# First raw-Bass version of the LoRA recommendation layer: split-precision f32r base matmul, clamped last-row correction by matmul, compacted gather of in-range table rows, and an overflow path

A Trainium2 kernel in raw Bass, reviewed for correctness before it was run.

## The reference

~~~python
import numpy as np
import jax
import jax.numpy as jnp
def _softmax(x, axis=-1):
    return jax.nn.softmax(x, axis=axis)
def _gelu(x):
    return jax.nn.gelu(x, approximate=True)
def _silu(x):
    return jax.nn.silu(x)
def _sigmoid(x):
    return jax.nn.sigmoid(x)
def _layernorm(x, axis=-1, eps=1e-05):
    m = jnp.mean(x, axis=axis, keepdims=True)
    v = jnp.var(x, axis=axis, keepdims=True)
    return (x - m) / jnp.sqrt(v + eps)
def _scatter_add(tgt, idx, src, axis=0):
    return tgt.at[idx].add(src)
def _segment_sum(src, seg, n):
    return jax.ops.segment_sum(src, seg, n)
kernel_name = 'mk_rec_standalone_d1_rec_r8_4a066f'
def setup_inputs(seed: int=0):
    np.random.seed(seed)
    _w = jnp.asarray
    def _rec_inputs():
        import jax
        import jax.numpy as jnp
        _rk = jax.random.key(seed)
        r_x = -0.000292821 + 1.00034 * jax.random.normal(jax.random.fold_in(_rk, 1), (2048, 1024), jnp.float32)
        r_user_indices = jax.random.randint(jax.random.fold_in(_rk, 2), (2048,), 1, 9999, jnp.int32)
        r_item_indices = jax.random.randint(jax.random.fold_in(_rk, 3), (2048,), 2, 9994, jnp.int32)
        return (r_x, r_user_indices, r_item_indices)
    r_x, r_user_indices, r_item_indices = _rec_inputs()
    def _L0_rec_setup():
        import jax, jax.numpy as jnp
        import numpy as np
        IN_F = 1024
        OUT_F = 1024
        R = 16
        NUM_USERS = 1250
        NUM_ITEMS = 1250
        BATCH = 512
        SCALING = 32.0 / 16.0
        key = jax.random.key(seed)
        ks = jax.random.split(key, 9)
        return {'x': jax.random.normal(ks[0], (BATCH, IN_F), dtype=jnp.float32), 'user_indices': jax.random.randint(ks[1], (BATCH,), 0, NUM_USERS, dtype=jnp.int32), 'item_indices': jax.random.randint(ks[2], (BATCH,), 0, NUM_ITEMS, dtype=jnp.int32), 'W_base': jax.random.normal(ks[3], (OUT_F, IN_F), dtype=jnp.float32) * 0.02, 'b_base': jax.random.normal(ks[4], (OUT_F,), dtype=jnp.float32) * 0.02, 'A': jax.random.normal(ks[5], (R, IN_F), dtype=jnp.float32) * 0.02, 'B_user': jax.random.normal(ks[6], (NUM_USERS, OUT_F, R), dtype=jnp.float32) * 0.02, 'B_item': jax.random.normal(ks[7], (NUM_ITEMS, OUT_F, R), dtype=jnp.float32) * 0.02, 'W_common': jax.random.normal(ks[8], (OUT_F, R), dtype=jnp.float32) * 0.02}
    _L0_rec_all = _L0_rec_setup()
    _L0_rec_in = {k: v for k, v in _L0_rec_all.items() if k in ('W_base', 'b_base', 'A', 'B_user', 'B_item', 'W_common')}
    del _L0_rec_all
    return {'r_x': r_x, 'r_user_indices': r_user_indices, 'r_item_indices': r_item_indices, 'L0_rec_W_base': _L0_rec_in['W_base'], 'L0_rec_b_base': _L0_rec_in['b_base'], 'L0_rec_A': _L0_rec_in['A'], 'L0_rec_B_user': _L0_rec_in['B_user'], 'L0_rec_B_item': _L0_rec_in['B_item'], 'L0_rec_W_common': _L0_rec_in['W_common']}
def reference(r_x, r_user_indices, r_item_indices, L0_rec_W_base, L0_rec_b_base, L0_rec_A, L0_rec_B_user, L0_rec_B_item, L0_rec_W_common):
    import jax
    import jax.numpy as jnp
    def _L0_rec_ref(x, user_indices, item_indices, W_base, b_base, A, B_user, B_item, W_common):
        import jax, jax.numpy as jnp
        import numpy as np
        IN_F = 1024
        OUT_F = 1024
        R = 16
        NUM_USERS = 1250
        NUM_ITEMS = 1250
        BATCH = 512
        SCALING = 32.0 / 16.0
        base = x @ W_base.T + b_base
        a = x @ A.T
        Bu = B_user[user_indices]
        Bi = B_item[item_indices]
        user_part = jnp.einsum('bor,br->bo', Bu, a)
        item_part = jnp.einsum('bor,br->bo', Bi, a)
        common_part = a @ W_common.T
        return base + SCALING * (user_part + item_part + common_part)
    y = _L0_rec_ref(r_x, r_user_indices, r_item_indices, L0_rec_W_base, L0_rec_b_base, L0_rec_A, L0_rec_B_user, L0_rec_B_item, L0_rec_W_common)
    return y
_drawn_inputs = setup_inputs
def setup_inputs(seed=0):
    import zlib
    import numpy as np
    out = dict(_drawn_inputs(seed))
    spreads = {}
    factors = {}
    for name, (base, spread) in spreads.items():
        noise = np.random.default_rng([zlib.crc32(name.encode()), seed]).standard_normal(out[name].shape)
        drawn = base * np.exp(spread * noise) if base else spread * noise
        out[name] = jnp.asarray(drawn.astype(out[name].dtype))
    for name, factor in factors.items():
        out[name] = (out[name] * factor).astype(out[name].dtype)
    return out
~~~

## The kernel

A first version; none has passed the check yet.

The kernel computes `x @ W.T + b` plus twice the user, item and common low-rank terms for 2048 samples in groups of three tiles. Each fp32 operand is split into an f32r high and low part, so that three fast matmuls stand in for one fp32 product. Out-of-range indices clamp to the last table row, so that row's contribution goes through a masked matmul. The few in-range entries of a group are packed by a one-hot matmul into at most 128 slots, gathered in chunks, multiplied on the Vector engine and scattered back by a selection matmul. A runtime branch handles any group with more than 128 in-range entries.

~~~python
from contextlib import ExitStack
import concourse.bass as bass
from concourse import mybir
P = 128
BATCH, IN_F, OUT_F, R = 2048, 1024, 1024, 16
ROWS = 1250
TABLES = 2
KC = IN_F // P
HALVES = OUT_F // 512
TILES = BATCH // P
GT = 3
GROUPS = -(-TILES // GT)
GS = GT * P
COLS = TILES * TABLES
GC = GT * TABLES
RB = 2
CHUNKS = R // RB
CHUNK = RB * OUT_F
SLOTS = 3
WSLOTS = 3
XH = KC // 2
ABSENT = float(1 << 16)
TABLE_CHUNKS = TABLES * ROWS * CHUNKS
NL = 3 * TABLES * R
NB = 2
NC = 3 * R
INFO = 2 + 2 * R
def tiles_of(g):
    return range(g * GT, min((g + 1) * GT, TILES))
def samples_of(g):
    return len(tiles_of(g)) * P
def rec_kernel(nc, idx, x_t, w_t, a_t, bias, common_t, table, out):
    f32, f32r, i32 = mybir.dt.float32, mybir.dt.float32r, mybir.dt.int32
    ALU, ACT, AX = mybir.AluOpType, mybir.ActivationFunctionType, mybir.AxisListType
    table_chunks = table.rearrange("n (c k) -> (n c) k", c=CHUNKS)
    ctx = ExitStack()
    with ctx:
        def sb(name, shape, dt=f32):
            return ctx.enter_context(nc.sbuf_tensor(name, shape, dt))
        def pb(name, shape):
            return ctx.enter_context(nc.psum_tensor(name, shape, f32))
        def sem(name):
            return ctx.enter_context(nc.semaphore(name))
        w_hi = sb("w_hi", [P, KC, OUT_F], f32r)
        w_lo = sb("w_lo", [P, KC, OUT_F], f32r)
        x_raw = sb("x_raw", [P, 2, XH * GS])
        x_hi = sb("x_hi", [P, 2, KC, GS], f32r)
        x_lo = sb("x_lo", [P, 2, KC, GS], f32r)
        a_raw = sb("a_raw", [P, KC, R])
        a_hl = sb("a_hl", [P, KC, 2 * R], f32r)
        last_w = sb("last_w", [NL + NB, OUT_F], f32r)
        common_w = sb("common_w", [NC, OUT_F], f32r)
        is_lo = sb("is_lo", [P, 2])
        lo_sign = sb("lo_sign", [P, 2])
        at_sb = sb("at_sb", [2 * R, GS])
        a_part = sb("a_part", [P, GT, R])
        a_all = sb("a_all", [P, TILES, R])
        a_hi = sb("a_hi", [P, GT, R], f32r)
        a_lo = sb("a_lo", [P, GT, R], f32r)
        low = sb("low", [P, GT, NL + NB + NC])
        last_t = sb("last_t", [NL + NB, 2, GS], f32r)
        common_a = sb("common_a", [NC, 2, GS], f32r)
        idx_i = sb("idx_i", [P, COLS], i32)
        row = sb("row", [P, COLS])
        wrap = sb("wrap", [P, COLS])
        in_mask = sb("in_mask", [P, GROUPS * GC])
        last_mask = sb("last_mask", [P, COLS])
        counts = sb("counts", [P, 2, GROUPS * GC])
        first = sb("first", [P, GROUPS, GC + 1])
        place = sb("place", [P, GROUPS * GC])
        info = sb("info", [P, TILES, TABLES, INFO], f32r)
        sample = sb("sample", [P, TILES])
        count_f = sb("count_f", [P, GS])
        below = sb("below", [P, P])
        ones = sb("ones", [P, P])
        ident = sb("ident", [P, P])
        onehot = sb("onehot", [P, GC, P], f32r)
        entry = sb("entry", [P, INFO])
        a_entry = sb("a_entry", [P, R])
        first_chunk = sb("first_chunk", [P, 1])
        chunk_no = sb("chunk_no", [P, CHUNKS])
        fetch = sb("fetch", [P, CHUNKS], i32)
        select = sb("select", [P, 2, GS], f32r)
        rows = sb("rows", [P, SLOTS, CHUNK])
        staging = sb("staging", [P, WSLOTS, OUT_F])
        out_sb = staging[:, 0:2, :]
        acc = staging[:, 2, :]
        acc_hi = sb("acc_hi", [P, OUT_F], f32r)
        acc_lo = sb("acc_lo", [P, OUT_F], f32r)
        longest = sb("longest", [P, 1])
        longest_i = sb("longest_i", [P, 1], i32)
        over = sb("over", [P, COLS])
        over_chunk = sb("over_chunk", [P, COLS])
        over_fetch_all = sb("over_fetch_all", [P, COLS, CHUNKS], i32)
        over_fetch = sb("over_fetch", [P, TABLES, CHUNKS], i32)
        over_a = sb("over_a", [P, TABLES, R])
        main_ps = [pb(f"main_ps{i}", [P, OUT_F]) for i in range(GT)]
        ps_a = pb("ps_a", [P, 512])
        ps_b = pb("ps_b", [P, 512])
        at_ps = ps_a[0:2 * R, 0:GS]
        common_ps = ps_a[0:NC, 0:GS]
        entry_ps = ps_a[:, GS:GS + INFO]
        a_ps = ps_b[:, 0:GT * 2 * R].rearrange("p (t r) -> p t r", r=2 * R)
        counts_ps = ps_b[:, 0:2 * COLS]
        last_ps = ps_b[0:NL + NB, P:P + GS]
        idx_loaded, a_loaded, last_loaded = sem("idx_loaded"), sem("a_loaded"), sem("last_loaded")
        common_loaded = sem("common_loaded")
        x_loaded = [sem(f"x_loaded{i}") for i in range(2)]
        w_loaded = [sem(f"w_loaded{i}") for i in range(WSLOTS)]
        gathered = [sem(f"gathered{i}") for i in range(SLOTS)]
        stored = [sem(f"stored{i}") for i in range(2)]
        consts_ready, masks_made = sem("consts_ready"), sem("masks_made")
        a_hi_done, x_hi_done, w_hi_done = sem("a_hi_done"), sem("x_hi_done"), sem("w_hi_done")
        at_copied, low_copied, shared_hi = sem("at_copied"), sem("low_copied"), sem("shared_hi")
        acc_hi_done, evacuated = sem("acc_hi_done"), sem("evacuated")
        dve_step = sem("dve_step")
        a_lo_done, x_lo_done, w_lo_done = sem("a_lo_done"), sem("x_lo_done"), sem("w_lo_done")
        in_mask_ready, counts_taken = sem("in_mask_ready"), sem("counts_taken")
        a_taken, low_ready, info_ready, onehot_ready = sem("a_taken"), sem("low_ready"), sem("info_ready"), sem("onehot_ready")
        entry_taken, fetch_ready, select_ready = sem("entry_taken"), sem("fetch_ready"), sem("select_ready")
        rows_used, acc_done, acc_lo_done, shared_ready = sem("rows_used"), sem("acc_done"), sem("acc_lo_done"), sem("shared_ready")
        longest_ready = sem("longest_ready")
        counts_done, at_done, a_done = sem("counts_done"), sem("at_done"), sem("a_done")
        entry_done, low_t_done, x_used, tile_done = sem("entry_done"), sem("low_t_done"), sem("x_used"), sem("tile_done")
        over_ready, over_gathered, over_used = sem("over_ready"), [sem(f"over_gathered{i}") for i in range(2)], sem("over_used")
        over_acc_done, over_stored = sem("over_acc_done"), sem("over_stored")
        def x_half(buf, g, half, k=None):
            return buf[:, g % 2, half * XH:(half + 1) * XH, 0:samples_of(g)]
        last_raw = staging[0:NL + NB, KC % WSLOTS, :]
        common_raw = staging[0:NC, (KC + 1) % WSLOTS, :]
        hi_tmp = acc_hi[0:NL + NB, :]
        def x_raw_half(g, half):
            n = samples_of(g)
            return x_raw[:, half, 0:XH * n].rearrange("p (k b) -> p k b", b=n)
        block = ctx.enter_context(nc.Block())
        @block.sync
        def _(sp):
            def load_x(g, half):
                if g >= 1:
                    sp.wait_ge(x_lo_done, 2 * (g - 1) + half + 1)
                n = samples_of(g)
                at = g * KC * GS + half * XH * n
                sp.dma_start(x_raw[:, half, 0:XH * n], x_t[:, at:at + XH * n]).then_inc(x_loaded[half], 16)
            def stage_free(n):
                if n >= WSLOTS:
                    sp.wait_ge(w_lo_done, n - WSLOTS + 1)
            def load_w(k):
                stage_free(k)
                sp.dma_start(staging[:, k % WSLOTS, :], w_t[:, k, :]).then_inc(w_loaded[k % WSLOTS], 16)
            sp.dma_start(idx_i[:, :], idx).then_inc(idx_loaded, 16)
            sp.dma_start(a_raw[:, :, :], a_t).then_inc(a_loaded, 16)
            load_x(0, 0)
            load_x(0, 1)
            for k in range(WSLOTS):
                load_w(k)
            for k in range(WSLOTS, KC):
                load_w(k)
            stage_free(KC)
            for part in range(3):
                for tab in range(TABLES):
                    at = (part * TABLES + tab) * R
                    sp.dma_start(last_raw[at:at + R, :],
                                 table[(tab + 1) * ROWS - 1, :].rearrange("(r o) -> r o", r=R)).then_inc(last_loaded, 16)
            for part in range(NB):
                sp.dma_start(last_raw[NL + part:NL + part + 1, :], bias).then_inc(last_loaded, 16)
            stage_free(KC + 1)
            for part in range(3):
                sp.dma_start(common_raw[part * R:(part + 1) * R, :], common_t).then_inc(common_loaded, 16)
            load_x(1, 0)
            load_x(1, 1)
            for t in range(TILES):
                if t % GT == 0 and t // GT + 2 < GROUPS:
                    load_x(t // GT + 2, 0)
                    load_x(t // GT + 2, 1)
                sp.wait_ge(evacuated, t + 1)
                sp.dma_start(out[t * P:(t + 1) * P, :], out_sb[:, t % 2, :]).then_inc(stored[t % 2], 16)
            for i in range(2):
                sp.wait_ge(stored[i], 16 * (TILES // 2))
        @block.gpsimd
        def _(pool):
            pool.memset(ones[:, :], 1.0).then_inc(masks_made, 1)
            pool.memset(in_mask[:, COLS:GROUPS * GC], 0.0).then_inc(consts_ready, 1)
            pool.memset(counts[:, :, :], 0.0).then_inc(consts_ready, 1)
            pool.memset(first[:, :, 0:1], 0.0).then_inc(consts_ready, 1)
            pool.memset(low[:, :, NL:NL + NB], 1.0).then_inc(consts_ready, 1)
            pool.iota(count_f[:, :], pattern=[[1, GS]], base=1, channel_multiplier=0,
                      allow_small_or_imprecise_dtypes=True).then_inc(consts_ready, 1)
            pool.iota(chunk_no[:, :], pattern=[[1, CHUNKS]], base=-CHUNKS, channel_multiplier=0,
                      allow_small_or_imprecise_dtypes=True).then_inc(consts_ready, 1)
            whole = TILES // GT * GT
            pool.iota(sample[:, 0:whole], pattern=[[0, whole // GT], [P, GT]], base=1, channel_multiplier=1,
                      allow_small_or_imprecise_dtypes=True).then_inc(consts_ready, 1)
            pool.iota(sample[:, whole:TILES], pattern=[[P, TILES - whole]], base=1, channel_multiplier=1,
                      allow_small_or_imprecise_dtypes=True).then_inc(consts_ready, 1)
            pool.wait_ge(masks_made, 1)
            pool.affine_select(out=below[:, :], in_=ones[:, :], compare_op=ALU.is_gt, fill=0.0, base=0,
                               pattern=[[1, P]], channel_multiplier=-1).then_inc(consts_ready, 1)
            pool.affine_select(out=ident[:, :], in_=ones[:, :], compare_op=ALU.is_equal, fill=0.0, base=0,
                               pattern=[[1, P]], channel_multiplier=-1).then_inc(consts_ready, 1)
            pool.memset(is_lo[:, :], 1.0).then_inc(masks_made, 1)
            pool.wait_ge(masks_made, 2)
            pool.affine_select(out=is_lo[:, 0:1], in_=is_lo[:, 0:1], compare_op=ALU.is_ge, fill=0.0,
                               base=-TABLES * R, pattern=[[0, 1]], channel_multiplier=1).then_inc(masks_made, 1)
            pool.affine_select(out=is_lo[:, 1:2], in_=is_lo[:, 1:2], compare_op=ALU.is_ge, fill=0.0,
                               base=-R, pattern=[[0, 1]], channel_multiplier=1).then_inc(masks_made, 1)
            pool.wait_ge(masks_made, 4)
            pool.affine_select(out=is_lo[:, 0:1], in_=is_lo[:, 0:1], compare_op=ALU.is_gt, fill=0.0,
                               base=2 * TABLES * R, pattern=[[0, 1]], channel_multiplier=-1).then_inc(masks_made, 1)
            pool.affine_select(out=is_lo[:, 1:2], in_=is_lo[:, 1:2], compare_op=ALU.is_gt, fill=0.0,
                               base=2 * R, pattern=[[0, 1]], channel_multiplier=-1).then_inc(consts_ready, 1)
            pool.wait_ge(masks_made, 5)
            pool.affine_select(out=is_lo[:, 0:1], in_=is_lo[:, 0:1], compare_op=ALU.not_equal, fill=1.0,
                               base=-(NL + 1), pattern=[[0, 1]], channel_multiplier=1).then_inc(consts_ready, 1)
            for s in range(SLOTS):
                pool.memset(rows[:, s, :], 0.0).then_inc(masks_made, 1)
            pool.wait_ge(masks_made, 5 + SLOTS)
            for g in range(GROUPS):
                pool.wait_ge(fetch_ready, g + 1)
                for c in range(CHUNKS):
                    n = g * CHUNKS + c
                    if n >= SLOTS:
                        pool.wait_ge(rows_used, n - SLOTS + 1)
                    pool.indirect_dma_start(
                        out=rows[:, n % SLOTS, :], out_offset=None, in_=table_chunks,
                        in_offset=bass.IndirectOffsetOnAxis(ap=fetch[:, c:c + 1], axis=0),
                        bounds_check=TABLE_CHUNKS - 1, oob_is_err=False).then_inc(gathered[n % SLOTS], 16)
            pool.wait_ge(longest_ready, 1)
            for i in range(2):
                pool.wait_ge(stored[i], 16 * (TILES // 2))
            with pool.If(pool.value_load(longest_i[0:1, 0:1], min_val=0, max_val=GC * P) > P):
                with pool.Fori(0, TILES) as t:
                    pool.wait_ge(over_ready, t + 1)
                    for n in range(TABLES * CHUNKS):
                        pool.wait_ge(over_used, t * (TABLES * CHUNKS) + n)
                        pool.indirect_dma_start(
                            out=rows[:, n % 2, :], out_offset=None, in_=table_chunks,
                            in_offset=bass.IndirectOffsetOnAxis(
                                ap=over_fetch[:, n // CHUNKS, n % CHUNKS:n % CHUNKS + 1], axis=0),
                            bounds_check=TABLE_CHUNKS - 1, oob_is_err=False).then_inc(over_gathered[n % 2], 16)
                    pool.wait_ge(over_acc_done, t + 1)
                    pool.dma_start(out[bass.ds(t * P, P), :], acc, accum_op=ALU.add).then_inc(over_stored, 16)
                    pool.wait_ge(over_stored, t * 16 + 16)
        @block.scalar
        def _(act):
            def split_x(g, half):
                act.wait_ge(x_loaded[half], 16 * (g + 1))
                if g >= 2:
                    act.wait_ge(x_used, g - 1)
                act.activation(x_half(x_hi, g, half), x_raw_half(g, half), ACT.Copy).then_inc(x_hi_done, 1)
            def split_w(k):
                act.wait_ge(w_loaded[k % WSLOTS], 16 * (k // WSLOTS + 1))
                act.activation(w_hi[:, k, :], staging[:, k % WSLOTS, :], ACT.Copy).then_inc(w_hi_done, 1)
            def copy_at(g):
                act.wait_ge(at_done, g + 1)
                if g >= 1:
                    act.wait_ge(a_done, g)
                n = samples_of(g)
                act.activation(at_sb[:, 0:n], at_ps[:, 0:n], ACT.Copy).then_inc(at_copied, 1)
            def copy_low(g):
                act.wait_ge(low_t_done, g + 1)
                if g >= 2:
                    act.wait_ge(tile_done, GT * (g - 1))
                n = samples_of(g)
                act.activation(last_t[:, g % 2, 0:n], last_ps[:, 0:n], ACT.Copy).then_inc(low_copied, 1)
                act.activation(common_a[:, g % 2, 0:n], common_ps[:, 0:n], ACT.Copy).then_inc(low_copied, 1)
            def split_acc(g):
                act.wait_ge(acc_done, g + 1)
                if g >= 1:
                    act.wait_ge(tile_done, GT * g)
                act.activation(acc_hi[:, :], acc, ACT.Copy).then_inc(acc_hi_done, 1)
            def evacuate(t):
                act.wait_ge(tile_done, t + 1)
                if t >= 2:
                    act.wait_ge(stored[t % 2], 16 * (t // 2))
                act.activation(out_sb[:, t % 2, :], main_ps[t % GT][:, :], ACT.Copy).then_inc(evacuated, 1)
            act.wait_ge(a_loaded, 16)
            act.activation(a_hl[:, :, 0:R], a_raw[:, :, :], ACT.Copy, scale=2.0).then_inc(a_hi_done, 1)
            split_x(0, 0)
            split_x(0, 1)
            split_w(0)
            copy_at(0)
            split_w(1)
            split_w(2)
            split_w(3)
            copy_low(0)
            for k in range(4, KC):
                split_w(k)
            act.wait_ge(last_loaded, 16 * (3 * TABLES + NB))
            act.activation(hi_tmp, last_raw, ACT.Copy).then_inc(shared_hi, 1)
            act.wait_ge(shared_ready, 1)
            act.wait_ge(common_loaded, 16 * 3)
            act.activation(hi_tmp[0:NC, :], common_raw, ACT.Copy).then_inc(shared_hi, 1)
            split_x(1, 0)
            split_x(1, 1)
            copy_at(1)
            split_acc(0)
            for t in tiles_of(0):
                evacuate(t)
            copy_low(1)
            split_x(2, 0)
            split_x(2, 1)
            copy_at(2)
            split_acc(1)
            evacuate(GT)
            evacuate(GT + 1)
            copy_low(2)
            for g in range(2, GROUPS):
                t = g * GT
                if g + 1 < GROUPS:
                    split_x(g + 1, 0)
                    split_x(g + 1, 1)
                evacuate(t - 1)
                if g + 1 < GROUPS:
                    copy_at(g + 1)
                split_acc(g)
                evacuate(t)
                if g + 1 < GROUPS:
                    copy_low(g + 1)
                    evacuate(t + 1)
        @block.vector
        def _(dve):
            steps = [0]
            def link(ins):
                steps[0] += 1
                ins.then_inc(dve_step, 1)
                dve.wait_ge(dve_step, steps[0])
            def split_x(g, half):
                dve.wait_ge(x_hi_done, 2 * g + half + 1)
                dve.tensor_tensor(x_half(x_lo, g, half), x_raw_half(g, half), x_half(x_hi, g, half).bitcast(f32),
                                  ALU.subtract).then_inc(x_lo_done, 1)
            def split_w(k):
                dve.wait_ge(w_hi_done, k + 1)
                dve.tensor_tensor(w_lo[:, k, :], staging[:, k % WSLOTS, :], w_hi[:, k, :].bitcast(f32),
                                  ALU.subtract).then_inc(w_lo_done, 1)
            def take_a(g):
                ts, n = tiles_of(g), len(tiles_of(g))
                t0, t1 = ts[0], ts[-1] + 1
                dve.wait_ge(a_done, g + 1)
                link(dve.tensor_copy(a_part[:, 0:n, :], a_ps[:, 0:n, 0:R]))
                dve.tensor_tensor(a_all[:, t0:t1, :], a_part[:, 0:n, :], a_ps[:, 0:n, R:2 * R],
                                  ALU.add).then_inc(a_taken, 1)
                dve.wait_ge(a_taken, g + 1)
                link(dve.tensor_copy(a_hi[:, 0:n, :], a_all[:, t0:t1, :]))
                link(dve.tensor_tensor(a_lo[:, 0:n, :], a_all[:, t0:t1, :], a_hi[:, 0:n, :].bitcast(f32), ALU.subtract))
                both = [P, n, TABLES, R]
                hi2 = a_hi[:, 0:n, :].bitcast(f32).unsqueeze(2).broadcast_to(both)
                lo2 = a_lo[:, 0:n, :].bitcast(f32).unsqueeze(2).broadcast_to(both)
                link(dve.tensor_copy(info[:, t0:t1, :, 2:2 + R], hi2))
                dve.tensor_copy(info[:, t0:t1, :, 2 + R:INFO], lo2).then_inc(info_ready, 1)
                if g >= 1:
                    dve.wait_ge(low_t_done, g)
                mask = last_mask[:, t0 * TABLES:t1 * TABLES].rearrange("p (t u) -> p t u", u=TABLES)
                mask = mask.unsqueeze(3).broadcast_to(both)
                for part, a2, a1 in ((0, hi2, a_hi), (1, hi2, a_hi), (2, lo2, a_lo)):
                    masked = low[:, 0:n, part * TABLES * R:(part + 1) * TABLES * R]
                    link(dve.tensor_tensor(masked.rearrange("p t (u r) -> p t u r", u=TABLES), a2, mask, ALU.mult))
                    at = NL + NB + part * R
                    common = dve.tensor_copy(low[:, 0:n, at:at + R], a1[:, 0:n, :].bitcast(f32))
                    if part < 2:
                        link(common)
                common.then_inc(low_ready, 1)
            def make_onehot(g):
                if g >= 1:
                    dve.wait_ge(entry_done, g)
                n = len(tiles_of(g)) * TABLES
                dve.tensor_tensor(onehot[:, 0:n, :], count_f[:, 0:P].unsqueeze(1).broadcast_to([P, n, P]),
                                  place[:, g * GC:g * GC + n].unsqueeze(2).broadcast_to([P, n, P]),
                                  ALU.is_equal).then_inc(onehot_ready, 1)
            def take_entries(g):
                dve.wait_ge(entry_done, g + 1)
                dve.tensor_copy(entry[:, :], entry_ps).then_inc(entry_taken, 1)
                dve.wait_ge(entry_taken, g + 1)
                link(dve.tensor_scalar(first_chunk[:, :], entry[:, 1:2], 0.0, ABSENT, ALU.is_equal, ALU.mult))
                link(dve.tensor_scalar(first_chunk[:, :], first_chunk[:, :], entry[:, 1:2], float(CHUNKS),
                                       ALU.add, ALU.mult))
                dve.tensor_scalar(fetch[:, :], chunk_no[:, :], first_chunk[:, 0:1], None, ALU.add).then_inc(fetch_ready, 1)
                link(dve.tensor_tensor(a_entry[:, :], entry[:, 2:2 + R], entry[:, 2 + R:INFO], ALU.add))
                if g >= 2:
                    dve.wait_ge(tile_done, GT * (g - 1))
                n = samples_of(g)
                dve.tensor_scalar(select[:, g % 2, 0:n], count_f[:, 0:n], entry[:, 0:1], None,
                                  ALU.is_equal).then_inc(select_ready, 1)
            def multiply_rows(buf, a_of, r, first_of_sum):
                if first_of_sum:
                    return dve.tensor_scalar(acc, buf, a_of(r), None, ALU.mult)
                return dve.scalar_tensor_tensor(acc, buf, a_of(r), acc, ALU.mult, ALU.add)
            def row_products(g):
                for c in range(CHUNKS):
                    n = g * CHUNKS + c
                    dve.wait_ge(gathered[n % SLOTS], 16 * (n // SLOTS + 1))
                    for j in range(RB):
                        r = c * RB + j
                        ins = multiply_rows(rows[:, n % SLOTS, j * OUT_F:(j + 1) * OUT_F],
                                            lambda r: a_entry[:, r:r + 1], r, r == 0)
                        if j < RB - 1:
                            link(ins)
                    ins.then_inc(rows_used, 1)
                    dve.wait_ge(rows_used, n + 1)
                    if g + 1 < GROUPS and g >= 1 and c in (3, 5):
                        split_x(g + 1, (c - 3) // 2)
                dve.engine_nop().then_inc(acc_done, 1)
                if g >= 1:
                    dve.wait_ge(tile_done, GT * g)
                dve.wait_ge(acc_hi_done, g + 1)
                dve.tensor_tensor(acc_lo[:, :], acc, acc_hi[:, :].bitcast(f32),
                                  ALU.subtract).then_inc(acc_lo_done, 1)
                dve.wait_ge(acc_lo_done, g + 1)
            dve.wait_ge(a_hi_done, 1)
            dve.scalar_tensor_tensor(a_hl[:, :, R:2 * R], a_raw[:, :, :], 2.0, a_hl[:, :, 0:R].bitcast(f32),
                                     ALU.mult, ALU.subtract).then_inc(a_lo_done, 1)
            dve.wait_ge(idx_loaded, 16)
            link(dve.tensor_copy(row[:, :], idx_i[:, :]))
            link(dve.tensor_scalar(wrap[:, :], row[:, :], 0.0, float(ROWS), ALU.is_lt, ALU.mult))
            link(dve.tensor_tensor(row[:, :], row[:, :], wrap[:, :], ALU.add))
            link(dve.tensor_scalar(row[:, :], row[:, :], 0.0, float(ROWS - 1), ALU.max, ALU.min))
            dve.wait_ge(consts_ready, 12)
            dve.tensor_scalar(in_mask[:, 0:COLS], row[:, :], float(ROWS - 1), None, ALU.is_lt).then_inc(in_mask_ready, 1)
            link(dve.tensor_scalar(last_mask[:, :], row[:, :], float(ROWS - 1), None, ALU.is_ge))
            row_v = row[:, :].rearrange("p (t u) -> p t u", u=TABLES)
            for tab in range(TABLES):
                link(dve.tensor_scalar(row_v[:, :, tab], row_v[:, :, tab], float(tab * ROWS + 1), None, ALU.add))
                link(dve.tensor_copy(info[:, :, tab, 0], sample[:, :]))
            link(dve.tensor_copy(info[:, :, :, 1], row_v))
            split_x(0, 0)
            split_x(0, 1)
            split_w(0)
            split_w(1)
            dve.wait_ge(counts_done, 1)
            dve.tensor_copy(counts[:, :, 0:COLS], counts_ps.rearrange("p (s c) -> p s c", s=2)).then_inc(counts_taken, 1)
            dve.wait_ge(counts_taken, 1)
            total = counts[:, 1, :].rearrange("p (g j) -> p g j", j=GC)
            for j in range(GC):
                link(dve.tensor_tensor(first[:, :, j + 1], first[:, :, j], total[:, :, j], ALU.add))
            place_v = place[:, :].rearrange("p (g j) -> p g j", j=GC)
            link(dve.tensor_tensor(place_v, counts[:, 0, :].rearrange("p (g j) -> p g j", j=GC),
                                   first[:, :, 0:GC], ALU.add))
            link(dve.scalar_tensor_tensor(place[:, :], place[:, :], 1.0, in_mask[:, :], ALU.add, ALU.mult))
            make_onehot(0)
            take_a(0)
            split_w(2)
            take_entries(0)
            for k in range(3, KC):
                split_w(k)
            link(dve.tensor_scalar(lo_sign[:, :], is_lo[:, :], -2.0, 1.0, ALU.mult, ALU.add))
            for i, (raw, to, n) in enumerate(((last_raw, last_w, NL + NB), (common_raw, common_w, NC))):
                dve.wait_ge(shared_hi, i + 1)
                link(dve.tensor_scalar(raw, raw, is_lo[0:n, i:i + 1], None, ALU.mult))
                dve.scalar_tensor_tensor(to[:, :], hi_tmp[0:n, :].bitcast(f32), lo_sign[0:n, i:i + 1], raw,
                                         ALU.mult, ALU.add).then_inc(shared_ready, 1)
            split_x(1, 0)
            split_x(1, 1)
            row_products(0)
            for g in range(1, GROUPS):
                take_a(g)
                make_onehot(g)
                take_entries(g)
                row_products(g)
            link(dve.tensor_reduce(longest[:, :], first[:, :, GC], axis=AX.X, op=ALU.max))
            dve.tensor_copy(longest_i[:, :], longest[:, :]).then_inc(longest_ready, 1)
            dve.wait_ge(longest_ready, 1)
            with dve.If(dve.value_load(longest_i[0:1, 0:1], min_val=0, max_val=GC * P) > P):
                link(dve.tensor_scalar(over[:, :], place[:, 0:COLS], float(P), None, ALU.is_gt))
                link(dve.tensor_scalar(over_chunk[:, :], over[:, :], -ABSENT, ABSENT, ALU.mult, ALU.add))
                link(dve.tensor_tensor(over_chunk[:, :], over_chunk[:, :], row[:, :], ALU.add))
                link(dve.tensor_scalar(over_chunk[:, :], over_chunk[:, :], float(CHUNKS), None, ALU.mult))
                link(dve.tensor_tensor(over_fetch_all[:, :, :], over_chunk[:, :].unsqueeze(2).broadcast_to([P, COLS, CHUNKS]),
                                       chunk_no[:, :].unsqueeze(1).broadcast_to([P, COLS, CHUNKS]), ALU.add))
                with dve.Fori(0, TILES) as t:
                    base = steps[0]
                    per_tile = TABLES + 1 + TABLES * R - TABLES * CHUNKS
                    def turn_link(ins, n):
                        ins.then_inc(dve_step, 1)
                        dve.wait_ge(dve_step, t * per_tile + (base + n))
                    dve.wait_ge(over_stored, t * 16)
                    for tab in range(TABLES):
                        turn_link(dve.tensor_scalar(over_a[:, tab, :], a_all[:, bass.ds(t, 1), :].squeeze(1),
                                                    over[:, bass.ds(t * TABLES + tab, 1)], None, ALU.mult), tab + 1)
                    turn_link(dve.tensor_copy(over_fetch[:, :, :], over_fetch_all[:, bass.ds(t * TABLES, TABLES), :]),
                              TABLES + 1)
                    dve.engine_nop().then_inc(over_ready, 1)
                    links = TABLES + 1
                    for n in range(TABLES * CHUNKS):
                        tab, c = divmod(n, CHUNKS)
                        dve.wait_ge(over_gathered[n % 2], t * (16 * TABLES * CHUNKS // 2) + 16 * (n // 2 + 1))
                        for j in range(RB):
                            r = c * RB + j
                            ins = multiply_rows(rows[:, n % 2, j * OUT_F:(j + 1) * OUT_F],
                                                lambda r: over_a[:, tab, r:r + 1], r, n == 0 and j == 0)
                            if j < RB - 1:
                                links += 1
                                turn_link(ins, links)
                        ins.then_inc(over_used, 1)
                        dve.wait_ge(over_used, t * (TABLES * CHUNKS) + n + 1)
                    dve.engine_nop().then_inc(over_acc_done, 1)
        @block.tensor
        def _(pe):
            def rank_a(g):
                pe.wait_ge(x_lo_done, 2 * g + 2)
                if g >= 1:
                    pe.wait_ge(low_copied, 2 * g)
                n = samples_of(g)
                for k in range(KC):
                    pe.matmul(at_ps[:, 0:n], a_hl[:, k, :], x_hi[:, g % 2, k, 0:n], start=(k == 0), stop=False)
                    last = pe.matmul(at_ps[0:R, 0:n], a_hl[:, k, 0:R], x_lo[:, g % 2, k, 0:n], start=False,
                                     stop=(k == KC - 1))
                last.then_inc(at_done, 1)
            def transpose_a(g):
                pe.wait_ge(at_copied, g + 1)
                if g >= 1:
                    pe.wait_ge(a_taken, g)
                else:
                    pe.wait_ge(counts_taken, 1)
                for j in range(len(tiles_of(g))):
                    last = pe.transpose(a_ps[:, j, :], at_sb[:, j * P:(j + 1) * P], ident[0:2 * R, 0:2 * R])
                last.then_inc(a_done, 1)
            def pack_entries(g):
                pe.wait_ge(onehot_ready, g + 1)
                pe.wait_ge(info_ready, g + 1)
                if g >= 1:
                    pe.wait_ge(entry_taken, g)
                cols = [(t, tab) for t in tiles_of(g) for tab in range(TABLES)]
                for c, (t, tab) in enumerate(cols):
                    last = pe.matmul(entry_ps, onehot[:, c, :], info[:, t, tab, :], start=(c == 0),
                                     stop=(c == len(cols) - 1))
                last.then_inc(entry_done, 1)
            def transpose_low(g):
                pe.wait_ge(low_ready, g + 1)
                if g >= 1:
                    pe.wait_ge(low_copied, 2 * g)
                for j in range(len(tiles_of(g))):
                    to = slice(j * P, (j + 1) * P)
                    pe.transpose(last_ps[:, to], low[:, j, 0:NL + NB], ident[:, :])
                    last = pe.transpose(common_ps[:, to], low[:, j, NL + NB:], ident[:, :])
                last.then_inc(low_t_done, 1)
            def base_step(t, half, k, start):
                g, j = divmod(t, GT)
                to = main_ps[t % GT][:, half * 512:(half + 1) * 512]
                b, o = slice(j * P, (j + 1) * P), slice(half * 512, (half + 1) * 512)
                pe.matmul(to, x_hi[:, g % 2, k, b], w_hi[:, k, o], start=start, stop=False)
                pe.matmul(to, x_hi[:, g % 2, k, b], w_lo[:, k, o], start=False, stop=False)
                return pe.matmul(to, x_lo[:, g % 2, k, b], w_hi[:, k, o], start=False, stop=False)
            def base(t, half):
                g = t // GT
                pe.wait_ge(x_lo_done, 2 * g + 2)
                pe.wait_ge(evacuated, t - GT + 1)
                for k in range(KC):
                    last = base_step(t, half, k, k == 0)
                if half == HALVES - 1 and t == tiles_of(g)[-1]:
                    last.then_inc(x_used, 1)
            def finish(t):
                g, j = divmod(t, GT)
                pe.wait_ge(shared_ready, 2)
                pe.wait_ge(low_copied, 2 * (g + 1))
                pe.wait_ge(select_ready, g + 1)
                b = slice(j * P, (j + 1) * P)
                for half in range(HALVES):
                    to = main_ps[t % GT][:, half * 512:(half + 1) * 512]
                    o = slice(half * 512, (half + 1) * 512)
                    pe.matmul(to, last_t[:, g % 2, b], last_w[:, o], start=False, stop=False)
                    pe.matmul(to, common_a[:, g % 2, b], common_w[:, o], start=False, stop=False)
                pe.wait_ge(acc_lo_done, g + 1)
                for half in range(HALVES):
                    to = main_ps[t % GT][:, half * 512:(half + 1) * 512]
                    o = slice(half * 512, (half + 1) * 512)
                    pe.matmul(to, select[:, g % 2, b], acc_hi[:, o], start=False, stop=False)
                    last = pe.matmul(to, select[:, g % 2, b], acc_lo[:, o], start=False, stop=True)
                last.then_inc(tile_done, 1)
            pe.wait_ge(consts_ready, 12)
            pe.wait_ge(masks_made, 1)
            pe.wait_ge(in_mask_ready, 1)
            pe.matmul(counts_ps[:, 0:COLS], below[:, :], in_mask[:, 0:COLS], start=True, stop=True)
            pe.matmul(counts_ps[:, COLS:2 * COLS], ones[:, :], in_mask[:, 0:COLS], start=True, stop=True).then_inc(counts_done, 1)
            pe.wait_ge(a_lo_done, 1)
            rank_a(0)
            for k in range(KC):
                pe.wait_ge(w_lo_done, k + 1)
                for t in tiles_of(0):
                    for half in range(HALVES):
                        last = base_step(t, half, k, k == 0)
                if k == KC - 1:
                    last.then_inc(x_used, 1)
                if k == 0:
                    transpose_a(0)
                elif k == 1:
                    pack_entries(0)
                elif k == 2:
                    transpose_low(0)
                elif k == KC - 2:
                    rank_a(1)
            finish(0)
            transpose_a(1)
            base(3, 0)
            finish(1)
            pack_entries(1)
            base(3, 1)
            finish(2)
            transpose_low(1)
            base(4, 0)
            base(4, 1)
            rank_a(2)
            finish(3)
            transpose_a(2)
            base(5, 0)
            pack_entries(2)
            base(5, 1)
            finish(4)
            transpose_low(2)
            for g in range(2, GROUPS):
                t, more = g * GT, g + 1 < GROUPS
                base(t, 0)
                base(t, 1)
                finish(t - 1)
                if more:
                    rank_a(g + 1)
                    base(t + 1, 0)
                    transpose_a(g + 1)
                    base(t + 1, 1)
                finish(t)
                if more:
                    pack_entries(g + 1)
                    base(t + 2, 0)
                    transpose_low(g + 1)
                    base(t + 2, 1)
                    finish(t + 1)
def kernel(**inputs):
    import numpy as np
    import concourse.bacc as bacc
    from concourse.bass_utils import run_bass_kernel_spmd
    a = {k: np.asarray(v) for k, v in inputs.items()}
    idx = np.stack([a["r_user_indices"].reshape(TILES, P), a["r_item_indices"].reshape(TILES, P)], axis=-1)
    x = a["r_x"].reshape(BATCH, KC, P).transpose(2, 1, 0)
    x_t = np.concatenate([x[:, :, g * GS:g * GS + samples_of(g)].reshape(P, -1) for g in range(GROUPS)], axis=1)
    tables = np.concatenate([a["L0_rec_B_user"], a["L0_rec_B_item"]], axis=0).transpose(0, 2, 1)
    arrays = {
        "idx": idx.transpose(1, 0, 2).reshape(P, COLS),
        "x_t": x_t,
        "w_t": a["L0_rec_W_base"].reshape(OUT_F, KC, P).transpose(2, 1, 0),
        "a_t": a["L0_rec_A"].reshape(R, KC, P).transpose(2, 1, 0),
        "bias": a["L0_rec_b_base"].reshape(1, OUT_F),
        "common_t": a["L0_rec_W_common"].T,
        "table": tables.reshape(TABLES * ROWS, R * OUT_F),
    }
    arrays = {k: np.ascontiguousarray(v) for k, v in arrays.items()}
    nc = bacc.Bacc("TRN2", target_bir_lowering=False, num_devices=1)
    args = [nc.dram_tensor(k, v.shape, mybir.dt.from_np(v.dtype), kind="ExternalInput").ap() for k, v in arrays.items()]
    args.append(nc.dram_tensor("out", (BATCH, OUT_F), mybir.dt.float32, kind="ExternalOutput").ap())
    rec_kernel(nc, *args)
    return run_bass_kernel_spmd(nc, [arrays], core_ids=[0]).results[0]["out"]
~~~

## The check

The check is the build for the chip, then a run in the instruction-level simulator with its race detector on. The run must end, and the outputs must be finite and agree with the reference within bounds. The ways it can end:

A. it passes
B. a data race: two accesses to the same memory (SBUF, PSUM or DRAM) that nothing orders, a PSUM bank conflict among them
C. a semaphore race: a wait that different increments can meet, or an increment or clear that is not ordered with a wait and can change what the wait sees
D. deadlock or hang: instructions wait on each other for ever, whether the build finds the cycle, the simulator stops, or the run times out
E. NaN or inf turns up in an output or on the way
F. wrong values: finite, but they differ from the reference by more than the check allows
G. a read of memory that was never written or still holds another tile's data, or an access out of bounds
H. the build refuses the kernel: no space, an operand or instruction that the hardware rules do not allow, or a check of the builder such as low-precision accumulation
I. the chip stops the program with an error

## The review, before the run

**Space.** SBUF comes to about 209.4 kB per partition, against roughly 213 kB usable. PSUM is three 2-bank `main_ps` tensors plus `ps_a` and `ps_b`, exactly eight banks. Both fit.

**Loads and staging.** `load_w(k)` waits `w_lo_done >= k-2`, so each `w_loaded` semaphore has one transfer in flight. `last_raw` (slot 2) follows k=5 and `common_raw` (slot 0) follows k=6. `last_loaded` is awaited at its full 128 and `common_loaded` at 48. `out_sb` reuse is covered by `tile_done`, which follows `shared_ready` 2 and `w_lo_done` 8. Safe.

**x buffers.** `x_used` is raised after the group's last base matmul. ACT waits `x_used >= g-1`, and the DVE follows through `x_hi_done`. Safe.

**Counts.** `consts_ready` gets exactly 12 increments. `masks_made` reaches 5, then 8 after the `rows` memsets. `evacuated`, `tile_done` and `stored` cover all 16 tiles, with 8 stores per output slot. Each counter has one engine or one transfer behind it, so no semaphore race was found.

**Deadlock.** `rank_a(1)` at k=6 needs `x_lo_done` 4. That needs only ACT and DVE work up to `split_w(7)` and the shared weights, and none of it needs PE past k=6. Later groups were walked through `finish(15)` with no cycle.

**Vector dependencies.** Read-after-write pairs go through `link` or an explicit wait, as with `a_taken`, `entry_taken` and `rows_used`. `acc` is rewritten only after `acc_hi_done` and `acc_lo_done`.

**Indices and values.**
- Absent slots fetch above `TABLE_CHUNKS - 1` and are skipped. They multiply zeroed or stale finite rows by `a_entry` = 0, and `select` matches nothing because `count_f` starts at 1.
- Row numbers reach 2500, which needs 12 significant bits in f32r.
- `is_lo` marks rows 32–63 and 97, matching the hi/lo layout of `low`.
- About 96 of 768 entries per group are in range, so the overflow branch should not run.

**Accumulation groups.** Groups sharing `ps_a` or `ps_b` are contiguous on PE, so no `start` breaks an open sum.

**PSUM bank sharing: the doubtful place.** `ps_a` holds `at_ps` and `common_ps` in columns 0–383, and `entry_ps` in columns 384–417, all in one 2 KiB bank.
- `pack_entries(g)` writes `entry_ps`, and the DVE reads it in `take_entries` with `dve.tensor_copy(entry[:, :], entry_ps).then_inc(entry_taken, 1)`.
- PE then runs `transpose_low(g)`, which writes `common_ps` (partitions 0–47) in the same bank.
- Its waits are `low_ready >= g+1` and, for g ≥ 1, `low_copied >= 2*g`.
- `low_ready` is raised in `take_a(g)`, which precedes `take_entries(g)` on the DVE. `low_copied` concerns group g-1. Neither covers the entry read.

For g=0, PE's k=2 step waits `w_lo_done >= 3`. `split_w(2)` raises that immediately before `take_entries(0)`, so it does not order the read either. For g=1, the `base(3, 1)` and `finish(2)` in between wait only on group 0, on the split of group 1's x, on the shared weights and on evacuation. Groups 2 to 5 have the same gap. On PE, `entry_taken` is awaited only by the next group's `pack_entries`.

ACT's `copy_low(g)` read of `common_ps` inherits the same lack of order against the DVE read. The Trainium skill's PSUM page says accesses by two engines to one bank and quadrant collide even at disjoint columns.

In time, 18 or more base matmuls usually separate the two accesses. Only a detector that works from ordering at bank granularity will report them. A byte-level or purely time-based check would let them through.

The other bank neighbours are ordered:
- `rank_a(g)` follows the previous entry read through `x_lo_done`.
- `transpose_a` follows `copy_low` through `rank_a`'s wait.
- `transpose_low` follows the `a_ps` reads through `low_ready`.

**Least trusted:** `transpose_low` against the `entry_ps` read. Next is builder acceptance of the dynamic `If`/`Fori` path.

Chances: A 33%, B 44%, C 3%, D 4%, E 2%, F 4%, G 2%, H 7%, I 1%.

Forecast: B

## The result

The version failed with a data race.

~~~text
PsumBankConflict: PSUM bank conflict (core 0): PE WRITE(ps_a) and the earlier DVE READ(ps_a) both use PSUM bank 6, partitions 0-31, and nothing orders them: the earlier instruction is DVE instruction #40 and engine PE is only synchronized with DVE instructions through #39. Two engines may not access one 2048-byte PSUM bank within the same 32-partition quadrant at the same time, reads included and whether or not their bytes overlap (here partitions 0-127 on DVE and 0-47 on PE): the bank is one single-ported RAM per partition and the hardware does not arbitrate. On trn2 the NEFF runs to completion and NRT reports TRAINIUM_NC_ERROR_TYPE_PSUM_COLLISION (NRT_EXEC_COMPLETED_WITH_ERR, code 1004), a colliding read can return corrupted data and a colliding Activation or DVE write is mostly dropped; measured for every pairing of a PE write, an Activation read or write and a DVE read or write in one block, clean across quadrants and across banks. Order the two with a semaphore wait, or put them on different banks. (neuron-cc's scheduler fences such pairs, in a pass concourse does not run; Tile serializes the accesses to each PSUM bank.)
Prior Instruction I-732 : DVE TensorCopy wait:S[entry_done]>=1 out=[dt.float32@entry_set:[[34, 128], [1, 34]]] in=[dt.float32@ps_a_set+384:[[512, 128], [1, 34]]]  update:S[entry_taken]++1
Current Instruction I-1573 :  PE Matmult out=[dt.float32@ps_a_set:[[512, 48], [1, 128]]] in=[dt.float32@ident_set:[[128, 128], [1, 128]], dt.float32@low_set+98:[[438, 128], [1, 48]]] start_tensor_calc=True stop_tensor_calc=True is_transpose=True tile_size=(128, 64) tile_position=(0, 0) 
~~~

## The repair

A later version passed the same check. Against the failing version:

~~~diff
--- before.py
+++ after.py
@@ -118,12 +118,12 @@
         in_mask_ready, counts_taken = sem("in_mask_ready"), sem("counts_taken")
         a_taken, low_ready, info_ready, onehot_ready = sem("a_taken"), sem("low_ready"), sem("info_ready"), sem("onehot_ready")
         entry_taken, fetch_ready, select_ready = sem("entry_taken"), sem("fetch_ready"), sem("select_ready")
-        rows_used, acc_done, acc_lo_done, shared_ready = sem("rows_used"), sem("acc_done"), sem("acc_lo_done"), sem("shared_ready")
+        rows_used, acc_lo_done, shared_ready = sem("rows_used"), sem("acc_lo_done"), sem("shared_ready")
         longest_ready = sem("longest_ready")
         counts_done, at_done, a_done = sem("counts_done"), sem("at_done"), sem("a_done")
         entry_done, low_t_done, x_used, tile_done = sem("entry_done"), sem("low_t_done"), sem("x_used"), sem("tile_done")
         over_ready, over_gathered, over_used = sem("over_ready"), [sem(f"over_gathered{i}") for i in range(2)], sem("over_used")
-        over_acc_done, over_stored = sem("over_acc_done"), sem("over_stored")
+        over_stored, over_cleared = sem("over_stored"), sem("over_cleared")
         def x_half(buf, g, half, k=None):
             return buf[:, g % 2, half * XH:(half + 1) * XH, 0:samples_of(g)]
         last_raw = staging[0:NL + NB, KC % WSLOTS, :]
@@ -227,17 +227,22 @@
             pool.wait_ge(longest_ready, 1)
             for i in range(2):
                 pool.wait_ge(stored[i], 16 * (TILES // 2))
+            last_chunk = pool.to_reg(TABLE_CHUNKS - 1)
             with pool.If(pool.value_load(longest_i[0:1, 0:1], min_val=0, max_val=GC * P) > P):
                 with pool.Fori(0, TILES) as t:
                     pool.wait_ge(over_ready, t + 1)
+                    pool.sem_inc(over_cleared, 1)
                     for n in range(TABLES * CHUNKS):
-                        pool.wait_ge(over_used, t * (TABLES * CHUNKS) + n)
+                        if n >= 2:
+                            pool.wait_ge(over_used, t * (TABLES * CHUNKS) + n - 1)
+                            pool.sem_inc(over_cleared, 1)
                         pool.indirect_dma_start(
                             out=rows[:, n % 2, :], out_offset=None, in_=table_chunks,
                             in_offset=bass.IndirectOffsetOnAxis(
                                 ap=over_fetch[:, n // CHUNKS, n % CHUNKS:n % CHUNKS + 1], axis=0),
-                            bounds_check=TABLE_CHUNKS - 1, oob_is_err=False).then_inc(over_gathered[n % 2], 16)
-                    pool.wait_ge(over_acc_done, t + 1)
+                            bounds_check=last_chunk, oob_is_err=False).then_inc(over_gathered[n % 2], 16)
+                    pool.wait_ge(over_used, (t + 1) * (TABLES * CHUNKS))
+                    pool.sem_inc(over_cleared, 1)
                     pool.dma_start(out[bass.ds(t * P, P), :], acc, accum_op=ALU.add).then_inc(over_stored, 16)
                     pool.wait_ge(over_stored, t * 16 + 16)
         @block.scalar
@@ -264,7 +269,7 @@
                 act.activation(last_t[:, g % 2, 0:n], last_ps[:, 0:n], ACT.Copy).then_inc(low_copied, 1)
                 act.activation(common_a[:, g % 2, 0:n], common_ps[:, 0:n], ACT.Copy).then_inc(low_copied, 1)
             def split_acc(g):
-                act.wait_ge(acc_done, g + 1)
+                act.wait_ge(rows_used, CHUNKS * (g + 1))
                 if g >= 1:
                     act.wait_ge(tile_done, GT * g)
                 act.activation(acc_hi[:, :], acc, ACT.Copy).then_inc(acc_hi_done, 1)
@@ -398,7 +403,6 @@
                     dve.wait_ge(rows_used, n + 1)
                     if g + 1 < GROUPS and g >= 1 and c in (3, 5):
                         split_x(g + 1, (c - 3) // 2)
-                dve.engine_nop().then_inc(acc_done, 1)
                 if g >= 1:
                     dve.wait_ge(tile_done, GT * g)
                 dve.wait_ge(acc_hi_done, g + 1)
@@ -467,7 +471,7 @@
                                        chunk_no[:, :].unsqueeze(1).broadcast_to([P, COLS, CHUNKS]), ALU.add))
                 with dve.Fori(0, TILES) as t:
                     base = steps[0]
-                    per_tile = TABLES + 1 + TABLES * R - TABLES * CHUNKS
+                    per_tile = TABLES + TABLES * R - TABLES * CHUNKS
                     def turn_link(ins, n):
                         ins.then_inc(dve_step, 1)
                         dve.wait_ge(dve_step, t * per_tile + (base + n))
@@ -475,10 +479,8 @@
                     for tab in range(TABLES):
                         turn_link(dve.tensor_scalar(over_a[:, tab, :], a_all[:, bass.ds(t, 1), :].squeeze(1),
                                                     over[:, bass.ds(t * TABLES + tab, 1)], None, ALU.mult), tab + 1)
-                    turn_link(dve.tensor_copy(over_fetch[:, :, :], over_fetch_all[:, bass.ds(t * TABLES, TABLES), :]),
-                              TABLES + 1)
-                    dve.engine_nop().then_inc(over_ready, 1)
-                    links = TABLES + 1
+                    dve.tensor_copy(over_fetch[:, :, :], over_fetch_all[:, bass.ds(t * TABLES, TABLES), :]).then_inc(over_ready, 1)
+                    links = TABLES
                     for n in range(TABLES * CHUNKS):
                         tab, c = divmod(n, CHUNKS)
                         dve.wait_ge(over_gathered[n % 2], t * (16 * TABLES * CHUNKS // 2) + 16 * (n // 2 + 1))
@@ -491,7 +493,6 @@
                                 turn_link(ins, links)
                         ins.then_inc(over_used, 1)
                         dve.wait_ge(over_used, t * (TABLES * CHUNKS) + n + 1)
-                    dve.engine_nop().then_inc(over_acc_done, 1)
         @block.tensor
         def _(pe):
             def rank_a(g):
@@ -507,7 +508,7 @@
             def transpose_a(g):
                 pe.wait_ge(at_copied, g + 1)
                 if g >= 1:
-                    pe.wait_ge(a_taken, g)
+                    pe.wait_ge(low_copied, 2 * g)
                 else:
                     pe.wait_ge(counts_taken, 1)
                 for j in range(len(tiles_of(g))):
@@ -516,8 +517,7 @@
             def pack_entries(g):
                 pe.wait_ge(onehot_ready, g + 1)
                 pe.wait_ge(info_ready, g + 1)
-                if g >= 1:
-                    pe.wait_ge(entry_taken, g)
+                pe.wait_ge(at_copied, g + 1)
                 cols = [(t, tab) for t in tiles_of(g) for tab in range(TABLES)]
                 for c, (t, tab) in enumerate(cols):
                     last = pe.matmul(entry_ps, onehot[:, c, :], info[:, t, tab, :], start=(c == 0),
@@ -525,8 +525,7 @@
                 last.then_inc(entry_done, 1)
             def transpose_low(g):
                 pe.wait_ge(low_ready, g + 1)
-                if g >= 1:
-                    pe.wait_ge(low_copied, 2 * g)
+                pe.wait_ge(entry_taken, g + 1)
                 for j in range(len(tiles_of(g))):
                     to = slice(j * P, (j + 1) * P)
                     pe.transpose(last_ps[:, to], low[:, j, 0:NL + NB], ident[:, :])
~~~

## Which parts matter

Each of these was run through the same check:

- only the part of the repair at lines 401 to 470 (from `dve.engine_nop().then_inc(acc_done, 1)`) of the failing version: failed with a data race, as before
- only the part of the repair at lines 478 to 494 (from `turn_link(dve.tensor_copy(over_fetch[:, :, :], over_fetch_all[:, bass.`) of the failing version: failed with a data race, as before
- only the part of the repair at lines 510 to 529 (from `pe.wait_ge(a_taken, g)`) of the failing version: passed the check

## Why

**The fault.** Two lines touch the `ps_a` bank with nothing between them. On the Vector engine, `take_entries(g)` runs `dve.tensor_copy(entry[:, :], entry_ps).then_inc(entry_taken, 1)`. On PE, `transpose_low(g)` runs `last = pe.transpose(common_ps[:, to], low[:, j, NL + NB:], ident[:, :])`.

`entry_ps` is `ps_a[:, GS:GS + INFO]`, columns 384 to 417 on all 128 partitions. `common_ps` is `ps_a[0:NC, 0:GS]`, columns 0 to 383 on partitions 0 to 47. The bytes are disjoint, but both views lie in one 2 KiB bank and share quadrants.

**How the message arises.** The Vector instruction waits `entry_done` at 1, so this is group 0. The PE instruction reads `low_set+98`, which is `NL + NB` with j = 0, so it is the first `common_ps` transpose of that group.

Counting Vector instructions from the start, waits excluded, gives these positions:
- setup up to `make_onehot(0)` is 1 to 26;
- `take_a(0)` is 27 to 38, and 38 raises `low_ready`;
- `split_w(2)` is 39 and raises `w_lo_done` to 3;
- the `entry` copy is 40.

PE at k = 2 waits `pe.wait_ge(w_lo_done, k + 1)`, which covers 39. It then issues 18 base matmuls and enters `transpose_low(0)`, whose only wait for g = 0 is `low_ready`, covering 38. PE is therefore ordered through 39 and not 40, exactly as the tool says.

By the code, later groups have the same gap. `low_ready` is raised before `take_entries(g)`, and `low_copied` at `2 * g` concerns group g-1. The only wait on `entry_taken` by PE was in the next group's `pack_entries`.

**What removes it.** The part at lines 510 to 529, alone, passed. Within it, `pe.wait_ge(entry_taken, g + 1)` in `transpose_low` is the line that orders the reported pair. The copy itself raises that semaphore, so the read is complete before PE writes the bank. That is a cure and not a silencing. It adds no cycle: `pack_entries(g)` stands before `transpose_low(g)` on PE, and the copy needs nothing later from PE.

The other changes in that part look like waits moved or made redundant:
- `entry_taken` at g in `pack_entries(g)` is now implied by `transpose_low(g-1)`.
- The dropped `low_copied` wait is already made in `rank_a(g)` and now again in `transpose_a(g)`.
- The dropped `a_taken` wait in `transpose_a(g)` is implied by `low_ready`, already awaited in `transpose_low(g-1)`.
- `at_copied` in `pack_entries(g)` was already awaited in `transpose_a(g)`.

The smallest repair suggested by this is the single added `entry_taken` wait, with the old waits kept (not run).

**What has nothing to do with it.** The part at lines 401 to 470 and the part at lines 478 to 494 each still failed with a data race. The removal of `acc_done`, the `over_cleared` increments, `last_chunk` and the overflow signalling are not needed for this check, since the PE part passed without them.

**Not settled.** The three PE lines were not run one by one. The messages of the two failing partial runs are not printed. The pass does not show that the overflow branch is right when entered: about 96 of 768 entries per group are expected in range, against a limit of 128, so the branch was probably not entered.

## On a chip

It could do harm. The Trainium skill's PSUM page says that a PE write and a Vector read in one bank and quadrant at once raise `PSUM_COLLISION`, and that the reader mostly gets wrong data even at disjoint columns; here that could corrupt the entries' sample numbers, table-row numbers and coefficients. An actual overlap in time is not shown: by the code 18 base matmuls separate the two in group 0, so the copy would have to run late.

## The review in hindsight

The review forecast B and named the exact pair, `transpose_low` against the `entry_ps` read.

The deciding step was to treat `ps_a` as one bank instead of three separate views, and then list every wait PE passes between `pack_entries(g)` and `transpose_low(g)`. The sentence "`split_w(2)` raises that immediately before `take_entries(0)`, so it does not order the read either" is the tool's "only synchronized with DVE instructions through #39" in other words. It also saw that `entry_taken` was awaited one group too late for this purpose, and that later groups share the gap.

It kept 33% for a pass; it noted that the accesses are usually far apart in time and that a byte-level or purely time-based check would let them through. The run shows that the checker goes by order and by bank.

One loose sentence did no harm: "Each counter has one engine or one transfer behind it" does not fit `last_loaded` and `common_loaded`, which have several transfers in flight. Those are safe because they are awaited only at their full totals, as the review says elsewhere for each.

## What to carry to other kernels

When several small results are packed into one PSUM bank, list every access by bank and 32-partition quadrant. Require an order between any two engines there, reads included, even where the columns are disjoint. A wait that protects the next write of the same columns is too late for a neighbour that writes the bank sooner. Check that the awaited semaphore is raised by the completion of the read itself, by that of a later compute instruction of the same engine, or by an instruction that waited for that completion, and not by the instruction just before the read. An increment on a trailing sequencer nop is not a completion signal unless its engine has waited for that completion, or drained, before it.
